# Moving the hidden-activation clipping of the FFN's second half from the Vector engine to the Scalar engine

A Trainium2 kernel in raw Bass, reviewed for correctness before it was run.

## The reference

~~~python
import numpy as np
import jax
import jax.numpy as jnp
def _softmax(x, axis=-1):
    return jax.nn.softmax(x, axis=axis)
def _gelu(x):
    return jax.nn.gelu(x, approximate=True)
def _silu(x):
    return jax.nn.silu(x)
def _sigmoid(x):
    return jax.nn.sigmoid(x)
def _layernorm(x, axis=-1, eps=1e-05):
    m = jnp.mean(x, axis=axis, keepdims=True)
    v = jnp.var(x, axis=axis, keepdims=True)
    return (x - m) / jnp.sqrt(v + eps)
def _scatter_add(tgt, idx, src, axis=0):
    return tgt.at[idx].add(src)
def _segment_sum(src, seg, n):
    return jax.ops.segment_sum(src, seg, n)
kernel_name = 'mk_xattn_ffn_d1_seqx_r8_069daa'
def setup_inputs(seed: int=0):
    np.random.seed(seed)
    _w = jnp.asarray
    def _rec_inputs():
        import jax
        import jax.numpy as jnp
        _rk = jax.random.key(seed)
        x = -0.0002928 + 1 * jax.random.normal(jax.random.fold_in(_rk, 1), (8, 128, 256), jnp.float32)
        _lenS = 128 - jax.random.randint(jax.random.fold_in(_rk, 7), (8,), 0, max(1, 128 // 4) + 1, jnp.int32)
        _lenS2 = 128 - jax.random.randint(jax.random.fold_in(_rk, 8), (8,), 0, max(1, 128 // 4) + 1, jnp.int32)
        _ctx_2048P = jax.random.normal(jax.random.fold_in(_rk, 11), (8, 16, 256), jnp.float32)
        _ctx_2048c = jax.random.dirichlet(jax.random.fold_in(_rk, 511), 0.3 * jnp.ones((16,), jnp.float32), (8, 128))
        _ctx_2048t = jnp.einsum('bsk,bkd->bsd', _ctx_2048c, _ctx_2048P)
        _ctx_2048t = _ctx_2048t * jax.lax.rsqrt(jnp.mean(jnp.square(_ctx_2048t)) + 1e-12) * 0.953939
        ctx_2048 = -1.39393e-06 + 0.999914 * (_ctx_2048t + 0.3 * jax.random.normal(jax.random.fold_in(_rk, 611), (8, 128, 256), jnp.float32))
        return (x, ctx_2048)
    x, ctx_2048 = _rec_inputs()
    def _L0_xattn_setup():
        import jax, jax.numpy as jnp
        import numpy as np
        B, S, E, NH = (2, 128, 256, 16)
        DH = E // NH
        EPS = 1e-06
        def _mlstm_forward(q, k, v, Wi, bi, Wf, bf, ln_scale):
            b, s, e = q.shape
            nh = Wi.shape[1]
            dh = e // nh
            x = jnp.concatenate([q, k, v], axis=-1)
            ig = (x @ Wi + bi).transpose(0, 2, 1)[..., None]
            fg = (x @ Wf + bf).transpose(0, 2, 1)[..., None]
            split = lambda t: t.reshape(b, s, nh, dh).transpose(0, 2, 1, 3)
            qh, kh, vh = (split(q), split(k), split(v))
            log_f = jax.nn.log_sigmoid(fg)
            log_f_cum = jnp.concatenate([jnp.zeros((b, nh, 1, 1), q.dtype), jnp.cumsum(log_f, axis=2)], axis=2)
            fg_mat = log_f_cum - jnp.transpose(log_f_cum, (0, 1, 3, 2))
            ltr = jnp.tril(jnp.ones((s, s), dtype=bool))
            log_fg = jnp.where(ltr, fg_mat[:, :, 1:, 1:], -jnp.inf)
            log_D = log_fg + jnp.transpose(ig, (0, 1, 3, 2))
            max_log_D = jnp.max(log_D, axis=-1, keepdims=True)
            D = jnp.exp(log_D - max_log_D)
            qk = jnp.einsum('bhsd,bhtd->bhst', qh, kh) / jnp.sqrt(jnp.asarray(dh, q.dtype))
            C = qk * D
            normalizer = jnp.maximum(jnp.abs(C.sum(-1, keepdims=True)), jnp.exp(-max_log_D))
            Cn = C / (normalizer + EPS)
            h = jnp.einsum('bhst,bhtd->bhsd', Cn, vh)
            mu = h.mean(-1, keepdims=True)
            var = ((h - mu) ** 2).mean(-1, keepdims=True)
            hn = (h - mu) * jax.lax.rsqrt(var + EPS)
            hn = hn * ln_scale.reshape(1, nh, 1, dh)
            return hn.transpose(0, 2, 1, 3).reshape(b, s, e)
        key = jax.random.key(seed)
        ks = jax.random.split(key, 6)
        q = jax.random.normal(ks[0], (B, S, E), dtype=jnp.float32)
        k = jax.random.normal(ks[1], (B, S, E), dtype=jnp.float32)
        v = jax.random.normal(ks[2], (B, S, E), dtype=jnp.float32)
        Wi = jax.random.normal(ks[3], (3 * E, NH), dtype=jnp.float32) * 0.02
        bi = jax.random.normal(ks[4], (NH,), dtype=jnp.float32) * 0.1
        Wf = jax.random.normal(ks[5], (3 * E, NH), dtype=jnp.float32) * 0.02
        bf = jnp.linspace(3.0, 6.0, NH, dtype=jnp.float32)
        ln_scale = jnp.ones((E,), dtype=jnp.float32)
        return {'q': q, 'k': k, 'v': v, 'Wi': Wi, 'bi': bi, 'Wf': Wf, 'bf': bf, 'ln_scale': ln_scale}
    _L0_xattn_all = _L0_xattn_setup()
    _L0_xattn_in = {k: v for k, v in _L0_xattn_all.items() if k in ('Wi', 'bi', 'Wf', 'bf', 'ln_scale')}
    del _L0_xattn_all
    def _L0_ffn_setup():
        import jax, jax.numpy as jnp
        import numpy as np
        ACT_BITS = 8
        EPS = 1e-05
        def act_quant(x, bits=ACT_BITS):
            qb = float(2 ** (bits - 1))
            scale = qb / jnp.clip(jnp.max(jnp.abs(x), axis=-1, keepdims=True), EPS)
            xq = jnp.clip(jnp.round(x * scale), -qb, qb - 1) / scale
            return x + jax.lax.stop_gradient(xq - x)
        def weight_quant(w):
            scale = 1.0 / jnp.clip(jnp.mean(jnp.abs(w)), EPS)
            wq = jnp.clip(jnp.round(w * scale), -1.0, 1.0) / scale
            return w + jax.lax.stop_gradient(wq - w)
        def fwht(x):
            shape = x.shape
            n = shape[-1]
            x = x.reshape(-1, n)
            h = 1
            while h < n:
                x = x.reshape(-1, n // (2 * h), 2, h)
                a, b = (x[..., 0, :], x[..., 1, :])
                x = jnp.stack([a + b, a - b], axis=-2).reshape(-1, n)
                h *= 2
            return (x * (1.0 / np.sqrt(n)).astype(np.float32)).reshape(shape)
        def bitlinear(x, w):
            return jnp.einsum('bsh,oh->bso', act_quant(x), weight_quant(w))
        def h_bitlinear(x, w):
            return jnp.einsum('bsh,oh->bso', act_quant(fwht(x)), weight_quant(w))
        key = jax.random.key(seed)
        k1, k2, k3, k4 = jax.random.split(key, 4)
        H, I = (256, 1024)
        B, S = (4, 256)
        std_in = 1.0 / np.sqrt(H)
        std_mid = 1.0 / np.sqrt(I)
        return {'x': jax.random.normal(k1, (B, S, H), dtype=jnp.float32), 'w_gate': jax.random.normal(k2, (I, H), dtype=jnp.float32) * std_in, 'w_up': jax.random.normal(k3, (I, H), dtype=jnp.float32) * std_in, 'w_down': jax.random.normal(k4, (H, I), dtype=jnp.float32) * std_mid}
    _L0_ffn_all = _L0_ffn_setup()
    _L0_ffn_in = {k: v for k, v in _L0_ffn_all.items() if k in ('w_gate', 'w_up', 'w_down')}
    del _L0_ffn_all
    return {'x': x, 'ctx_2048': ctx_2048, 'L0_xattn_Wi': _L0_xattn_in['Wi'], 'L0_xattn_bi': _L0_xattn_in['bi'], 'L0_xattn_Wf': _L0_xattn_in['Wf'], 'L0_xattn_bf': _L0_xattn_in['bf'], 'L0_xattn_ln_scale': _L0_xattn_in['ln_scale'], 'L0_ffn_w_gate': _L0_ffn_in['w_gate'], 'L0_ffn_w_up': _L0_ffn_in['w_up'], 'L0_ffn_w_down': _L0_ffn_in['w_down']}
def reference(x, ctx_2048, L0_xattn_Wi, L0_xattn_bi, L0_xattn_Wf, L0_xattn_bf, L0_xattn_ln_scale, L0_ffn_w_gate, L0_ffn_w_up, L0_ffn_w_down):
    import jax
    import jax.numpy as jnp
    def _L0_xattn_ref(q, k, v, Wi, bi, Wf, bf, ln_scale):
        import jax, jax.numpy as jnp
        import numpy as np
        B, S, E, NH = (2, 128, 256, 16)
        DH = E // NH
        EPS = 1e-06
        def _mlstm_forward(q, k, v, Wi, bi, Wf, bf, ln_scale):
            b, s, e = q.shape
            nh = Wi.shape[1]
            dh = e // nh
            x = jnp.concatenate([q, k, v], axis=-1)
            ig = (x @ Wi + bi).transpose(0, 2, 1)[..., None]
            fg = (x @ Wf + bf).transpose(0, 2, 1)[..., None]
            split = lambda t: t.reshape(b, s, nh, dh).transpose(0, 2, 1, 3)
            qh, kh, vh = (split(q), split(k), split(v))
            log_f = jax.nn.log_sigmoid(fg)
            log_f_cum = jnp.concatenate([jnp.zeros((b, nh, 1, 1), q.dtype), jnp.cumsum(log_f, axis=2)], axis=2)
            fg_mat = log_f_cum - jnp.transpose(log_f_cum, (0, 1, 3, 2))
            ltr = jnp.tril(jnp.ones((s, s), dtype=bool))
            log_fg = jnp.where(ltr, fg_mat[:, :, 1:, 1:], -jnp.inf)
            log_D = log_fg + jnp.transpose(ig, (0, 1, 3, 2))
            max_log_D = jnp.max(log_D, axis=-1, keepdims=True)
            D = jnp.exp(log_D - max_log_D)
            qk = jnp.einsum('bhsd,bhtd->bhst', qh, kh) / jnp.sqrt(jnp.asarray(dh, q.dtype))
            C = qk * D
            normalizer = jnp.maximum(jnp.abs(C.sum(-1, keepdims=True)), jnp.exp(-max_log_D))
            Cn = C / (normalizer + EPS)
            h = jnp.einsum('bhst,bhtd->bhsd', Cn, vh)
            mu = h.mean(-1, keepdims=True)
            var = ((h - mu) ** 2).mean(-1, keepdims=True)
            hn = (h - mu) * jax.lax.rsqrt(var + EPS)
            hn = hn * ln_scale.reshape(1, nh, 1, dh)
            return hn.transpose(0, 2, 1, 3).reshape(b, s, e)
        return _mlstm_forward(q, k, v, Wi, bi, Wf, bf, ln_scale)
    def _L0_ffn_ref(x, w_gate, w_up, w_down):
        import jax, jax.numpy as jnp
        import numpy as np
        ACT_BITS = 8
        EPS = 1e-05
        def act_quant(x, bits=ACT_BITS):
            qb = float(2 ** (bits - 1))
            scale = qb / jnp.clip(jnp.max(jnp.abs(x), axis=-1, keepdims=True), EPS)
            xq = jnp.clip(jnp.round(x * scale), -qb, qb - 1) / scale
            return x + jax.lax.stop_gradient(xq - x)
        def weight_quant(w):
            scale = 1.0 / jnp.clip(jnp.mean(jnp.abs(w)), EPS)
            wq = jnp.clip(jnp.round(w * scale), -1.0, 1.0) / scale
            return w + jax.lax.stop_gradient(wq - w)
        def fwht(x):
            shape = x.shape
            n = shape[-1]
            x = x.reshape(-1, n)
            h = 1
            while h < n:
                x = x.reshape(-1, n // (2 * h), 2, h)
                a, b = (x[..., 0, :], x[..., 1, :])
                x = jnp.stack([a + b, a - b], axis=-2).reshape(-1, n)
                h *= 2
            return (x * (1.0 / np.sqrt(n)).astype(np.float32)).reshape(shape)
        def bitlinear(x, w):
            return jnp.einsum('bsh,oh->bso', act_quant(x), weight_quant(w))
        def h_bitlinear(x, w):
            return jnp.einsum('bsh,oh->bso', act_quant(fwht(x)), weight_quant(w))
        gate = bitlinear(x, w_gate)
        up = bitlinear(x, w_up)
        intermediate = jax.nn.silu(gate) * up
        return h_bitlinear(intermediate, w_down)
    x = x + _L0_xattn_ref(_layernorm(x, axis=-1), ctx_2048, ctx_2048, L0_xattn_Wi, L0_xattn_bi, L0_xattn_Wf, L0_xattn_bf, L0_xattn_ln_scale)
    x = x + _L0_ffn_ref(_layernorm(x, axis=-1), L0_ffn_w_gate, L0_ffn_w_up, L0_ffn_w_down)
    return x
_drawn_inputs = setup_inputs
def setup_inputs(seed=0):
    import zlib
    import numpy as np
    out = dict(_drawn_inputs(seed))
    spreads = {'L0_xattn_ln_scale': (1.0, 0.2)}
    factors = {'L0_xattn_bi': 64.0, 'L0_xattn_Wf': 3.45}
    for name, (base, spread) in spreads.items():
        noise = np.random.default_rng([zlib.crc32(name.encode()), seed]).standard_normal(out[name].shape)
        drawn = base * np.exp(spread * noise) if base else spread * noise
        out[name] = jnp.asarray(drawn.astype(out[name].dtype))
    for name, factor in factors.items():
        out[name] = (out[name] * factor).astype(out[name].dtype)
    return out
~~~

## The kernel before

This version passed the check below.

Parts that the change does not touch are left out, as marked.

~~~python
from contextlib import ExitStack
import numpy as np
import concourse.bass as bass
from concourse import mybir
P = 128
B, S, E, NH = 8, 128, 256, 16
DH = E // NH
I = 1024
NJ = 4
HG = NH // NJ
EC = E // P
IC = I // P
VW = 32
EPS_LN, EPS_M, EPS_Q = 1e-5, 1e-6, 1e-5
QB = 128.0
MAGIC = 12582912.0
LOWEST = -3.0e38
HC = P // DH
FIRST = P + 6 * 2 * NH + 4 * NH + 2 + HC
SECOND = P + E + HG * S
ALU = mybir.AluOpType
ACT = mybir.ActivationFunctionType
AX = mybir.AxisListType
# ... lines 24 to 29 left out
def build(nc, x_h, ctx_h, ctxt_h, first_h, second_h, wg_h, wu_h, wd_h, out_h, scratch):
    with ExitStack() as ctx:
        def sb(name, shape, dt=F32):
            return ctx.enter_context(nc.sbuf_tensor(name, shape, dt))
        def sem(name):
            return ctx.enter_context(nc.semaphore(name))
        bank = [ctx.enter_context(nc.psum_tensor(f"bank{i}", [P, 512], F32)) for i in range(4)]
        pair = [ctx.enter_context(nc.psum_tensor(f"pair{i}", [P, 1024], F32)) for i in range(2)]
        bank += [pair[0][:, 0:512], pair[0][:, 512:1024], pair[1][:, 0:512], pair[1][:, 512:1024]]
        x = sb("x", [P, B, E])
        v = sb("v", [P, B * NH, DH])
        ctxt = sb("ctxt", [P, EC, B, S])
        first = sb("first", [P, FIRST])
        second = sb("second", [P, SECOND])
        ident = first[:, 0:P]
        wgate = first[:, P:P + 6 * 2 * NH].rearrange("p (c w) -> p c w", c=3 * EC)
        adder = first[:, FIRST - HC - 2 - 4 * NH:FIRST - HC - 2]
        bias = first[:, FIRST - HC - 2:FIRST - HC]
        mask = first[:, FIRST - HC:FIRST]
        had = second[:, 0:P]
        ln = second[:, P:P + E]
        ind = second[0:12, P + E:SECOND]
        wkv = sb("wkv", [P, EC, 2 * NH])
        identb = sb("identb", [P, P], BF16)
        indb = sb("indb", [12, HG * S], BF16)
        ones = sb("ones", [P, P])
        mhalf = sb("mhalf", [P, NH])
        stats = sb("stats", [P, B, 6])
        mv = sb("mv", [P, B, 2])
        veps = sb("veps", [P, B])
        rstd = sb("rstd", [P, B])
        qt = sb("qt", [P, EC, B, S])
        logits = sb("logits", [P, 2, HG, B, NJ])
        gm = sb("gm", [P, 2, S])
        parts = sb("parts", [P, 3, 2, S], BF16)
        rest = sb("rest", [P, 2, 2, S])
        enm = sb("enm", [P, HG, B, NJ])
        vsum = sb("vsum", [P, B * NH])
        vaug = sb("vaug", [P, B * NH, VW])
        glhs = sb("glhs", [15, B * NJ, S], BF16)
        grhs = sb("grhs", [15, HG, B * NJ, S], BF16)
        qblk = sb("qblk", [P, 2, EC, HC, S])
        dt_ = sb("dt", [P, NJ, HG * S])
        dtiles = [dt_[:, j, :] for j in range(NJ)] + [v[:, 32 * j:32 * j + 32, :].rearrange("p h d -> p (h d)")
                                                      for j in range(NJ)]
        cmat = sb("cmat", [P, NJ, HG * S])
        hsq = sb("hsq", [P, 2, NH, DH])
        small = sb("small", [P, 2, 8, NH])
        hn = sb("hn", [P, 2, NH, DH + 1])
        hln = sb("hln", [P, 2, E])
        x1 = sb("x1", [P, B, E])
        xn = x1
        logit_rows = cmat[:, 0, :]
        fabs, fexp, fln, fmin = (cmat[:, 2, S * n:S * n + S] for n in range(4))
        logf, fcum, mrun, mrow = (cmat[:, 3, S * n:S * n + S] for n in range(4))
        hts = sb("hts", [P, HG * S])
        stats2 = sb("stats2", [P, 2, 6])
        mv2 = sb("mv2", [P, 2, 2])
        veps2 = sb("veps2", [P, 2])
        rstd2 = sb("rstd2", [P, 2])
        y = sb("y", [P, 2, E])
        tiny = sb("tiny", [P, 2, 8])
        yq = sb("yq", [P, 2, E])
        xq = sb("xq", [P, B, E], BF16)
        wf = [sb(f"wf{n}", [P, 2048]) for n in range(3)]
        wneg = sb("wneg", [P, 2048], BF16)
        wq = [sb(f"wq{n}", [P, 2048], BF16) for n in range(3)]
        wsum = sb("wsum", [P, 3])
        wmean = sb("wmean", [P, 3])
        wthr = sb("wthr", [P, 2, 3])
        gsc = sb("gsc", [P, B])
        usc = sb("usc", [P, B])
        xqt = sb("xqt", [P, B, EC, P], BF16)
        sg = wf[0].rearrange("p (u n) -> p u n", u=2)
        hqi = wf[1][:, 0:512].bitcast(BF16)
        hqt = wf[1][:, 512:1024].bitcast(BF16)
        inter = qt[:, 0, :, :].rearrange("p b s -> p (b s)")
        bf1 = cmat[:, 0:2, :].rearrange("p a n -> p (a n)")
        bf2 = cmat[:, 2:4, :].rearrange("p a n -> p (a n)")
        bf3 = v[:, 0:I // DH, :].rearrange("p h d -> p (h d)")
        it = dt_[:, 0:2, :].rearrange("p a n -> p (a n)")
        hq = dt_[:, 2:4, :].rearrange("p a n -> p (a n)")
        ftiny = sb("ftiny", [P, 2, 6])
        outb = sb("outb", [P, 2, E])
        first_in = sem("first_in")
        second_in = sem("second_in")
        ctxt_in = sem("ctxt_in")
        v_in = sem("v_in")
        pool_const = sem("pool_const")
        zero_ok = sem("zero_ok")
        identb_ok = sem("identb_ok")
        indb_ok = sem("indb_ok")
        wkv_ok = sem("wkv_ok")
        stats_ok = sem("stats_ok")
        mv_ok = sem("mv_ok")
        veps_ok = sem("veps_ok")
        rstd_ok = sem("rstd_ok")
        xn_ok = sem("xn_ok")
        qtp_ok = sem("qtp_ok")
        qt_ok = sem("qt_ok")
        logitp_ok = sem("logitp_ok")
        logitr_ok = sem("logitr_ok")
        logitn_ok = sem("logitn_ok")
        logit_ok = sem("logit_ok")
        gatep_ok = sem("gatep_ok")
        fabs_ok = sem("fabs_ok")
        fexp_ok = sem("fexp_ok")
        fln_ok = sem("fln_ok")
        gate_step = sem("gate_step")
        mrow_ok = sem("mrow_ok")
        mrowt_ok = sem("mrowt_ok")
        enm_ok = sem("enm_ok")
        parts_ok = sem("parts_ok")
        ind_in = sem("ind_in")
        parts_out = sem("parts_out")
        rows_in = sem("rows_in")
        low_in = [sem(f"low_in{k}") for k in range(2)]
        vsum_ok = sem("vsum_ok")
        vaug_ok = sem("vaug_ok")
        wabs_ok = sem("wabs_ok")
        wtot_ok = sem("wtot_ok")
        wmean_ok = sem("wmean_ok")
        wthr_ok = sem("wthr_ok")
        wneg_ok = sem("wneg_ok")
        wq_ok = sem("wq_ok")
        q_ok = sem("q_ok")
        expo_ok = sem("expo_ok")
        exp_ok = sem("exp_ok")
        mask_ok = sem("mask_ok")
        qk_ok = sem("qk_ok")
        c_ok = sem("c_ok")
        pv_ok = sem("pv_ok")
        hts_ok = sem("hts_ok")
        nat_ok = sem("nat_ok")
        hsq_ok = sem("hsq_ok")
        den_ok = sem("den_ok")
        dene_ok = sem("dene_ok")
        rden_ok = sem("rden_ok")
        hvar_ok = sem("hvar_ok")
        rden2_ok = sem("rden2_ok")
        hvr_ok = sem("hvr_ok")
        hve_ok = sem("hve_ok")
        hrs_ok = sem("hrs_ok")
        hfac_ok = sem("hfac_ok")
        hn_ok = sem("hn_ok")
        hout_ok = sem("hout_ok")
        hln_ok = sem("hln_ok")
        x1_ok = sem("x1_ok")
        stats2_ok = sem("stats2_ok")
        mv2_ok = sem("mv2_ok")
        veps2_ok = sem("veps2_ok")
        rstd2_ok = sem("rstd2_ok")
        y_ok = sem("y_ok")
        ymax_ok = sem("ymax_ok")
        yclip_ok = sem("yclip_ok")
        yrec_ok = sem("yrec_ok")
        yk_ok = sem("yk_ok")
        yq_ok = sem("yq_ok")
        xq_ok = sem("xq_ok")
        xqt_in = [sem(f"xqt_in{b}") for b in range(B)]
        gate_ok = sem("gate_ok")
        up_ok = sem("up_ok")
        silu_ok = sem("silu_ok")
        inter_ok = sem("inter_ok")
        bf1_ok = sem("bf1_ok")
        bf2_ok = sem("bf2_ok")
        bf3_ok = sem("bf3_ok")
        bf2d_ok = sem("bf2d_ok")
# ... lines 198 to 204 left out
        hk_ok = sem("hk_ok")
        hq_ok = sem("hq_ok")
        hqi_ok = sem("hqi_ok")
        hqtp_ok = sem("hqtp_ok")
        hqt_ok = sem("hqt_ok")
        down_ok = sem("down_ok")
        outb_ok = sem("outb_ok")
# ... lines 212 to 219 left out
        gate2, up2 = bank[0:2], bank[2:4]
        tr2, had2 = pair[0], pair[1]
        groups = [(b, j) for b in range(B) for j in range(NJ)]
        NG = len(groups)
        def stage(eng, to, src, half, gap, done):
            s4, d4 = (t[:, 512 * half:512 * half + 512].rearrange("p (a m n) -> p m a n", m=2, n=P * gap)
                      for t in (src, to))
            for m, op in enumerate((ALU.add, ALU.subtract)):
                eng.tensor_tensor(d4[:, m, :, :], s4[:, 0, :, :], s4[:, 1, :, :], op).then_inc(done, 1)
        @block.sync
# ... lines 230 to 259 left out
        def _(act):
            act.dma_start(first[:, :], first_h).then_inc(first_in, 16)
            act.dma_start(ctxt[:, :, :, :], ctxt_h).then_inc(ctxt_in, 16)
            for b in range(B):
                act.wait_ge(qtp_ok, b + 1)
                nc.scalar.copy(qt[:, :, b, :], bank[4 + b % 2][:, 0:E].rearrange("p (c s) -> p c s", c=EC)
                               ).then_inc(qt_ok, 1)
            def head_blocks(b):
                after(act, qk_ok, NJ * (b - 1))
                for h in range(HC):
                    nc.scalar.activation(qblk[:, b % 2, :, h, :], qt[:, :, b, :], ACT.Copy, scale=mask[:, h:h + 1]
                                         ).then_inc(q_ok, 1)
            def abs_sum(n):
                act.wait_ge(wf_in[n], 16)
                after(act, wabs_ok, n)
                nc.scalar.activation(wneg[:, :], wf[n][:, :], ACT.Abs, accum_out=wsum[:, n:n + 1]
                                     ).then_inc(wabs_ok, 1)
            act.wait_ge(logitp_ok, 1)
            nc.scalar.copy(logit_rows, bank[0][:, :]).then_inc(logitr_ok, 1)
            abs_sum(0)
            act.wait_ge(gatep_ok, 1)
            nc.scalar.activation(fabs[:, :], bank[3][:, 0:S], ACT.Abs, bias=bias[:, 1:2]).then_inc(fabs_ok, 1)
            act.wait_ge(fabs_ok, 1)
            nc.scalar.activation(fexp[:, :], fabs[:, :], ACT.Exp, scale=-1.0).then_inc(fexp_ok, 1)
            act.wait_ge(fexp_ok, 1)
            nc.scalar.activation(fln[:, :], fexp[:, :], ACT.Ln, bias=1.0).then_inc(fln_ok, 1)
            act.wait_ge(first_in, 16)
            act.wait_ge(qt_ok, B)
            head_blocks(0)
            act.wait_ge(mrowt_ok, 1)
            nc.scalar.activation(enm[:, :, :, :].rearrange("p h b j -> p (h b j)"), bank[1][:, 0:P], ACT.Exp,
                                 scale=-1.0).then_inc(enm_ok, 1)
            abs_sum(1)
            abs_sum(2)
            head_blocks(1)
            def evacuate(b):
                act.wait_ge(pv_ok, NJ * (b + 1))
                after(act, nat_ok, b)
                nc.scalar.copy(hts[:, :], pvt[:, :]).then_inc(hts_ok, 1)
            def square(b):
                act.wait_ge(nat_ok, b + 1)
                after(act, hvar_ok, b - 1)
                nc.scalar.activation(hsq[:, b % 2, :, :], nat[:, :, 0:DH], ACT.Square).then_inc(hsq_ok, 1)
                after(act, hln_ok, b - 1)
                nc.scalar.copy(hn[:, b % 2, :, :], nat[:, :, 0:DH + 1]).then_inc(hn_ok, 1)
            def exps(b):
                if b == 1:
                    act.wait_ge(vaug_ok, 1)
                for j in range(NJ):
                    n = NJ * b + j
                    act.wait_ge(expo_ok, n + 1)
                    after(act, c_ok, n - 2 * NJ + 1)
                    nc.scalar.activation(dtiles[n % (2 * NJ)], expo_bank[n % 2][:, :], ACT.Exp).then_inc(exp_ok, 1)
            exps(0)
            for b in range(B + 1):
                if b >= 1:
                    square(b - 1)
                if b + 1 < B:
                    exps(b + 1)
                if b == 0:
                    evacuate(b)
                if b + 2 < B:
                    head_blocks(b + 2)
                if 0 < b < B:
                    evacuate(b)
            def silu(b):
                act.wait_ge(gate_ok, b + 1)
                after(act, inter_ok, b - 1)
                for hf in range(2):
                    nc.scalar.activation(sg[:, b % 2, 512 * hf:512 * hf + 512], gate2[hf][:, :], ACT.Silu,
                                         scale=gsc[:, b:b + 1]).then_inc(silu_ok, 1)
            def channels(b, half):
                act.wait_ge(itp_ok, 2 * b + 1 + half)
                after(act, had_ok, b)
                nc.scalar.copy(it[:, 512 * half:512 * half + 512], tr2[:, 512 * half:512 * half + 512]
                               ).then_inc(it_ok, 1)
            for i in range(-3, B + 1):
                if 0 <= i - 1:
                    act.wait_ge(hqtp_ok, i)
                    after(act, down_ok, i - 1)
                    nc.scalar.copy(hqt[:, :], tr2.bitcast(BF16)[:, 0:I]).then_inc(hqt_ok, 1)
                if i + 3 < B:
                    silu(i + 3)
                if 0 <= i < B:
                    act.wait_ge(hk_ok, i + 1)
                    after(act, hqi_ok, i)
                    nc.scalar.activation(hq[:, :], had2[:, :], ACT.Copy, bias=MAGIC, scale=ftiny[:, i % 2, 3:4]
                                         ).then_inc(hq_ok, 1)
                if 0 <= i + 1 < B:
                    channels(i + 1, 0)
                    channels(i + 1, 1)
        @block.gpsimd
        def _(pool):
            nc.gpsimd.memset(ones[:, :], 1.0).then_inc(pool_const, 1)
            nc.gpsimd.memset(mhalf[:, :], -0.5).then_inc(pool_const, 1)
            for n in range(2):
                sl = slice(4 * n, 4 * n + 4)
                pool.wait_ge(mv_ok, 4 * n + 4)
                nc.gpsimd.tensor_scalar(veps[:, sl], mv[:, sl, 1], EPS_LN, 1.0, ALU.add, ALU.mult
                                        ).then_inc(veps_ok, 1)
                pool.wait_ge(veps_ok, n + 1)
                pool.wait_ge(pool_const, 2)
                nc.gpsimd.tensor_tensor(rstd[:, sl], veps[:, sl], mhalf[:, 0:4], ALU.pow).then_inc(rstd_ok, 1)
            nc.gpsimd.memset(glhs[:, :, :], 1.0).then_inc(pool_const, 1)
            nc.gpsimd.memset(vaug[:, :, DH:VW], 0.0).then_inc(zero_ok, 1)
            pool.wait_ge(zero_ok, 1)
            nc.gpsimd.memset(vaug[:, :, DH:DH + 1], 1.0).then_inc(pool_const, 1)
            pool.wait_ge(vsum_ok, 2)
            nc.gpsimd.tensor_tensor(vaug[:, :, 0:DH], v[:, :, :],
                                    vsum[:, :].rearrange("p (h o) -> p h o", o=1).to_broadcast([P, B * NH, DH]),
                                    ALU.add).then_inc(vaug_ok, 1)
            pool.wait_ge(parts_out, 16)
            pool.wait_ge(pool_const, 3)
            for k in range(1, 3):
                pool.dma_start(glhs[HG * k:HG * k + HG, :, :],
                               scratch[:, k, 0, :].rearrange("(h g) t -> h g t", h=HG)).then_inc(low_in[k - 1], 16)
            def select(b, j):
                n = NJ * b + j
                pool.wait_ge(exp_ok, n + 1)
                d = dtiles[n % (2 * NJ)].rearrange("p (h s) -> p h s", h=HG)
                nc.gpsimd.affine_select(out=d, in_=d, compare_op=ALU.is_ge, fill=0.0, base=0,
                                        pattern=[[0, HG], [1, S]], channel_multiplier=-1).then_inc(mask_ok, 1)
            def head_factor(b, half):
                u = b % 2
                sl = slice(8 * half, 8 * half + 8)
                if half == 0:
                    pool.wait_ge(hvr_ok, b + 1)
                    after(pool, hout_ok, b - 1)
                    nc.gpsimd.tensor_scalar(small[:, u, 5, :], small[:, u, 4, :], 1.0 / DH, EPS_M, ALU.mult,
                                            ALU.add).then_inc(hve_ok, 1)
                    pool.wait_ge(hve_ok, b + 1)
                nc.gpsimd.tensor_tensor(small[:, u, 6, sl], small[:, u, 5, sl], mhalf[:, sl], ALU.pow
                                        ).then_inc(hrs_ok, 1)
                if half == 1:
                    pool.wait_ge(hrs_ok, 2 * b + 2)
                    nc.gpsimd.tensor_tensor(small[:, u, 7, :], small[:, u, 6, :], small[:, u, 1, :], ALU.mult
                                            ).then_inc(hfac_ok, 1)
            def rstd_ffn(b):
                u = b % 2
                pool.wait_ge(mv2_ok, b + 1)
                after(pool, yk_ok, 3 * (b - 1))
                nc.gpsimd.tensor_scalar(veps2[:, u:u + 1], mv2[:, u, 1:2], EPS_LN, 1.0, ALU.add, ALU.mult
                                        ).then_inc(veps2_ok, 1)
                pool.wait_ge(veps2_ok, b + 1)
                nc.gpsimd.tensor_tensor(rstd2[:, u:u + 1], veps2[:, u:u + 1], mhalf[:, 0:1], ALU.pow
                                        ).then_inc(rstd2_ok, 1)
            for b in range(-1, B + 2):
                if b + 1 < B:
                    for j in range(NJ):
                        select(b + 1, j)
                if 0 <= b - 1 < B - 1:
                    head_factor(b - 1, 0)
                    head_factor(b - 1, 1)
                if 0 <= b - 2 < B - 2:
                    rstd_ffn(b - 2)
            for b in range(B):
                pool.wait_ge(bf1_ok, 2 * b + 1)
                after(pool, bf3d_ok, 2 * b)
                stage(nc.gpsimd, bf2, bf1, 1, 2, bf2d_ok)
                pool.wait_ge(bf2d_ok, 2 * (b + 1))
                after(pool, itp_ok, 2 * b)
                stage(nc.gpsimd, bf3, bf2, 1, 1, bf3d_ok)
                if b == 2:
                    head_factor(B - 1, 0)
                    head_factor(B - 1, 1)
                    rstd_ffn(B - 2)
                if b == 3:
                    rstd_ffn(B - 1)
        @block.tensor
        def _(pe):
            pe.wait_ge(first_in, 16)
            def part_logits(w, src):
                for hf in range(2):
# ... lines 433 to 521 left out
            def transposed(b, half):
                if half == 0:
                    pe.wait_ge(bf3_ok, 2 * (b + 1))
                    after(pe, hqt_ok, b - 1)
                else:
                    pe.wait_ge(bf3d_ok, 2 * (b + 1))
                    after(pe, outb_ok, b - 1)
                for k in range(4 * half, 4 * half + 4):
                    last = nc.tensor.transpose(tr2[:, P * k:P * k + P], bf3[:, P * k:P * k + P], ident[:, :])
                last.then_inc(itp_ok, 1)
            def project(b, n):
# ... lines 533 to 544 left out
            def hadamard(b):
                after(pe, hq_ok, b)
                for k in range(IC):
                    if k % (IC // 2) == 0:
# ... lines 549 to 552 left out
            def ints_transposed(b):
                pe.wait_ge(hqi_ok, b + 1)
                pe.wait_ge(it_ok, min(2 * b + 3, 2 * B))
                for k in range(IC):
                    last = nc.tensor.transpose(tr2.bitcast(BF16)[:, P * k:P * k + P], hqi[:, P * k:P * k + P],
                                               identb[:, :])
                last.then_inc(hqtp_ok, 1)
            def down(b):
                pe.wait_ge(hqt_ok, b + 1)
                pe.wait_ge(it_ok, 2 * min(b + 2, B))
                for k in range(IC):
                    last = nc.tensor.matmul(tr2[:, 512:512 + E], hqt[:, P * k:P * k + P],
                                            wq[2][:, E * k:E * k + E], start=(k == 0), stop=(k == IC - 1))
                last.then_inc(down_ok, 1)
# ... lines 567 to 590 left out
        def _(dve):
            for n in range(2):
# ... lines 593 to 604 left out
                for b in range(4 * n, 4 * n + 4):
                    nc.vector.tensor_scalar(xn[:, b, :], x[:, b, :], mv[:, b, 0:1], rstd[:, b:b + 1],
                                            ALU.subtract, ALU.mult).then_inc(xn_ok, 1)
            dve.wait_ge(second_in, 16)
            nc.vector.tensor_copy(indb[:, :], ind[:, :]).then_inc(indb_ok, 1)
# ... lines 610 to 620 left out
            dve.wait_ge(fabs_ok, 1)
            nc.vector.tensor_scalar(fmin[:, :], fg, bias[:, 1:2], 0.0, ALU.add, ALU.min
                                    ).then_inc(gate_step, 1)
            dve.wait_ge(gate_step, 1)
            dve.wait_ge(fln_ok, 1)
            nc.vector.tensor_tensor(logf[:, :], fmin[:, :], fln[:, :], ALU.subtract).then_inc(gate_step, 1)
            dve.wait_ge(gate_step, 2)
            dve.wait_ge(pool_const, 1)
            nc.vector.tensor_tensor_scan(fcum[:, :], ones[:, :], logf[:, :], 0.0, ALU.mult, ALU.add
                                         ).then_inc(gate_step, 1)
            dve.wait_ge(gate_step, 3)
            nc.vector.scalar_tensor_tensor(out=gm[:, 0, :], in0=ig, scalar=bias[:, 0:1], in1=fcum[:, :],
                                           op0=ALU.add, op1=ALU.subtract).then_inc(gate_step, 1)
            dve.wait_ge(gate_step, 4)
            nc.vector.tensor_tensor_scan(mrun[:, :], gm[:, 0, :], gm[:, 0, :], LOWEST, ALU.max, ALU.max
# ... lines 636 to 640 left out
            for n in range(3):
                cur = gm[:, :, :] if n == 0 else rest[:, n - 1, :, :]
                nc.vector.tensor_copy(parts[:, n, :, :], cur).then_inc(parts_ok, 1)
                if n < 2:
                    dve.wait_ge(parts_ok, n + 1)
                    nc.vector.tensor_tensor(rest[:, n, :, :], cur, parts[:, n, :, :], ALU.subtract
                                            ).then_inc(gate_step, 1)
                    dve.wait_ge(gate_step, 7 + n)
# ... lines 649 to 656 left out
            def quantise_weight(n):
# ... lines 658 to 661 left out
                nc.vector.scalar_tensor_tensor(out=wq[n][:, :], in0=wf[n][:, :], scalar=wthr[:, 0, n:n + 1],
                                               in1=wneg[:, :], op0=ALU.is_gt, op1=ALU.subtract
                                               ).then_inc(wq_ok, 1)
            def weighted(b, j):
# ... lines 666 to 701 left out
            def residual_step(b, n):
# ... lines 703 to 721 left out
                elif n == 5:
                    dve.wait_ge(mv2_ok, b + 1)
                    nc.vector.tensor_scalar(y[:, u, :], x1[:, b, :], mv2[:, u, 0:1], None, ALU.subtract
                                            ).then_inc(y_ok, 1)
                elif n == 6:
                    dve.wait_ge(y_ok, b + 1)
                    nc.vector.tensor_reduce(tiny[:, u, 0:1], y[:, u, :], AX.X, ALU.max, apply_absolute_value=True
                                            ).then_inc(ymax_ok, 1)
            def token_step(b, n):
                u = b % 2
                ti = tiny[:, u, :]
                if n == 0:
                    dve.wait_ge(rstd2_ok, b + 1)
                    dve.wait_ge(ymax_ok, b + 1)
                    nc.vector.tensor_scalar(ti[:, 1:2], ti[:, 0:1], rstd2[:, u:u + 1], EPS_Q, ALU.mult, ALU.max
                                            ).then_inc(yclip_ok, 1)
                elif n == 1:
                    dve.wait_ge(yclip_ok, b + 1)
                    nc.vector.reciprocal(ti[:, 2:3], ti[:, 1:2]).then_inc(yrec_ok, 1)
                    nc.vector.tensor_scalar(gsc[:, b:b + 1], ti[:, 1:2], wmean[:, 0:1], 1.0 / QB, ALU.mult, ALU.mult
                                            ).then_inc(yk_ok, 1)
                    nc.vector.tensor_scalar(usc[:, b:b + 1], ti[:, 1:2], wmean[:, 1:2], 1.0 / (QB * 32.0),
                                            ALU.mult, ALU.mult).then_inc(yk_ok, 1)
                elif n == 2:
                    dve.wait_ge(yrec_ok, b + 1)
                    nc.vector.tensor_scalar(ti[:, 3:4], ti[:, 2:3], rstd2[:, u:u + 1], QB, ALU.mult, ALU.mult
                                            ).then_inc(yk_ok, 1)
                elif n == 3:
                    dve.wait_ge(yk_ok, 3 * (b + 1))
                    nc.vector.tensor_scalar(yq[:, u, :], y[:, u, :], ti[:, 3:4], MAGIC, ALU.mult, ALU.add
                                            ).then_inc(yq_ok, 1)
                elif n == 4:
                    dve.wait_ge(yq_ok, b + 1)
                    nc.vector.tensor_scalar(xq[:, b, :], yq[:, u, :], MAGIC, QB - 1, ALU.subtract, ALU.min
                                            ).then_inc(xq_ok, 1)
            def finish(head=-1, residual=-1, token=-1):
                for n in range(7):
                    if head >= 0:
                        head_step(head, n)
                    if residual >= 0:
                        residual_step(residual, n)
                    if token >= 0:
                        token_step(token, n)
            def product(b):
                dve.wait_ge(silu_ok, 2 * (b + 1))
                dve.wait_ge(up_ok, b + 1)
                after(dve, bf1_ok, 2 * b)
                for hf in range(2):
                    last = nc.vector.tensor_tensor(inter[:, 512 * hf:512 * hf + 512], up2[hf][:, :],
                                                   sg[:, b % 2, 512 * hf:512 * hf + 512], ALU.mult)
                last.then_inc(inter_ok, 1)
            def first_stage(b, half):
                dve.wait_ge(inter_ok, b + 1)
                after(dve, bf2_ok, 2 * b)
                after(dve, bf2d_ok, 2 * b)
                nc.vector.tensor_tensor(bf1[:, 512 * half:512 * half + 512], inter[:, 0:512], inter[:, 512:I],
                                        ALU.subtract if half else ALU.add).then_inc(bf1_ok, 1)
            def later_stages(b):
                dve.wait_ge(bf1_ok, 2 * (b + 1))
                after(dve, bf3_ok, 2 * b)
                stage(nc.vector, bf2, bf1, 0, 2, bf2_ok)
                dve.wait_ge(bf2_ok, 2 * (b + 1))
                after(dve, itp_ok, 2 * b)
                stage(nc.vector, bf3, bf2, 0, 1, bf3_ok)
            def hidden_scale(b, c):
                ft = ftiny[:, b % 2, :]
                dve.wait_ge(had_ok, b + 1)
                nc.vector.tensor_reduce(ft[:, 0:1], had2[:, :], AX.X, ALU.max, apply_absolute_value=True
                                        ).then_inc(hmax_ok, 1)
                if c < B:
                    first_stage(c, 1)
                dve.wait_ge(hmax_ok, b + 1)
                nc.vector.tensor_scalar(ft[:, 1:2], ft[:, 0:1], usc[:, b:b + 1], EPS_Q, ALU.mult, ALU.max
                                        ).then_inc(hclip_ok, 1)
                dve.wait_ge(hclip_ok, b + 1)
                nc.vector.reciprocal(ft[:, 2:3], ft[:, 1:2]).then_inc(hrec_ok, 1)
                nc.vector.tensor_scalar(ft[:, 4:5], ft[:, 1:2], wmean[:, 2:3], 1.0 / QB, ALU.mult, ALU.mult
                                        ).then_inc(hrec_ok, 1)
                dve.wait_ge(hrec_ok, 2 * (b + 1))
                nc.vector.tensor_scalar(ft[:, 3:4], ft[:, 2:3], usc[:, b:b + 1], QB, ALU.mult, ALU.mult
                                        ).then_inc(hk_ok, 1)
                if c < B:
                    first_stage(c, 0)
            def hidden_ints(b):
                dve.wait_ge(hq_ok, b + 1)
                after(dve, hqtp_ok, b)
                nc.vector.tensor_scalar(hqi[:, :], hq[:, :], MAGIC, QB - 1, ALU.subtract, ALU.min
                                        ).then_inc(hqi_ok, 1)
            def result(b):
                u = b % 2
                dve.wait_ge(down_ok, b + 1)
                after(dve, out_done[u], 16 * (b // 2))
                nc.vector.scalar_tensor_tensor(out=outb[:, u, :], in0=tr2[:, 512:512 + E],
                                               scalar=ftiny[:, u, 4:5], in1=x1[:, b, :], op0=ALU.mult,
                                               op1=ALU.add).then_inc(outb_ok, 1)
            for b in range(B):
                for j in range(NJ):
                    weighted(b, j)
                if b == 0:
                    thresholds()
                finish(b - 1, b - 2, b - 3)
                if b < 3:
                    quantise_weight(b)
            for b in range(3):
                product(b)
                if b < 2:
                    first_stage(b, 1)
                    first_stage(b, 0)
                    later_stages(b)
            for i in range(B + 1):
                if i < B:
                    hidden_scale(i, i + 2)
                if i == 0:
                    finish(head=B - 1, residual=B - 2)
                if i == 1:
                    finish(residual=B - 1)
                if 0 <= i - 1:
                    result(i - 1)
                if i < B:
                    hidden_ints(i)
                if i + 3 < B:
                    product(i + 3)
                if i + 2 < B:
                    later_stages(i + 2)
                if i <= 2:
                    finish(token=B - 3 + i)
def kernel(**inputs):
    import concourse.bacc as bacc
    from concourse.bass_utils import run_bass_kernel_spmd as run
    f = {k: np.asarray(a) for k, a in inputs.items()}
    ctx_n = f["ctx_2048"]
    wif = np.concatenate([f["L0_xattn_Wi"], f["L0_xattn_Wf"]], axis=1).reshape(3, E, 2 * NH)
    i128 = np.arange(P)
    parity = (i128[:, None] & i128[None, :])
    bits = np.zeros_like(parity)
    for n in range(7):
        bits ^= (parity >> n) & 1
    h128 = (1 - 2 * bits).astype(np.float32)
    bias = np.stack([np.broadcast_to(f[k].reshape(NJ, HG).T[:, None, :], (HG, B, NJ)).reshape(P)
                     for k in ("L0_xattn_bi", "L0_xattn_bf")], axis=1)
    head_mask = (i128[:, None] // DH == np.arange(HC)).astype(np.float32) / np.float32(np.sqrt(DH))
    indicator = np.zeros((P, HG * S), np.float32)
    indicator[0:3 * HG] = np.repeat(np.tile(np.eye(HG, dtype=np.float32), (3, 1)), S, axis=1)
    arrays = {
        "x_in_dram": f["x"].transpose(1, 0, 2),
        "ctx_in_dram": ctx_n.transpose(1, 0, 2).reshape(S, B * NH, DH),
        "ctxt_in_dram": ctx_n.reshape(B, S, EC, P).transpose(3, 2, 0, 1),
        "first_in_dram": np.concatenate([
            np.eye(P, dtype=np.float32),
            wif.reshape(3 * EC, P, 2 * NH).transpose(1, 0, 2).reshape(P, 6 * 2 * NH),
            np.kron(np.eye(2, dtype=np.float32), np.tile(np.eye(2 * NH, dtype=np.float32), (EC, 1))), bias, head_mask], axis=1),
        "second_in_dram": np.concatenate([
            h128, np.broadcast_to(f["L0_xattn_ln_scale"], (P, E)), indicator], axis=1),
        "wg_in_dram": f["L0_ffn_w_gate"].T.reshape(EC, P, I).transpose(1, 0, 2).reshape(P, EC * I),
        "wu_in_dram": f["L0_ffn_w_up"].T.reshape(EC, P, I).transpose(1, 0, 2).reshape(P, EC * I),
        "wd_in_dram": f["L0_ffn_w_down"].T.reshape(IC, P, E).transpose(1, 0, 2).reshape(P, IC * E),
    }
    arrays = {k: np.ascontiguousarray(a) for k, a in arrays.items()}
    nc = bacc.Bacc("TRN2", target_bir_lowering=False, num_devices=1)
    args = [nc.dram_tensor(k, a.shape, mybir.dt.from_np(a.dtype), kind="ExternalInput").ap()
            for k, a in arrays.items()]
    out = nc.dram_tensor("out_dram", (S, B, E), F32, kind="ExternalOutput").ap()
    scratch = nc.dram_tensor("parts_scratch", (P, 3, 2, S), BF16, kind="Internal").ap()
    build(nc, *args, out, scratch)
    r = run(nc, [arrays], core_ids=[0])
    return np.ascontiguousarray(r.results[0]["out_dram"].transpose(1, 0, 2))
~~~

## The change

The step that turns the rounded hidden values into clipped bf16 integers leaves the busy Vector engine for the Scalar engine. The Scalar engine computes `Relu(MAGIC + QB - 1 - hq)`, which is 127 minus the clipped integer and lies in 0..255, so bf16 holds it exactly. The copy out of PSUM after the transpose then restores the sign and offset with `scale=-1.0, bias=QB - 1`. A one-column constant `top`, set by a GpSimd memset and guarded by its own semaphore, supplies the Relu bias.

~~~diff
--- before.py
+++ after.py
@@ -108,16 +108,18 @@
         bf2 = cmat[:, 2:4, :].rearrange("p a n -> p (a n)")
         bf3 = v[:, 0:I // DH, :].rearrange("p h d -> p (h d)")
         it = dt_[:, 0:2, :].rearrange("p a n -> p (a n)")
         hq = dt_[:, 2:4, :].rearrange("p a n -> p (a n)")
+        top = sb("top", [P, 1])
         ftiny = sb("ftiny", [P, 2, 6])
         outb = sb("outb", [P, 2, E])
         first_in = sem("first_in")
         second_in = sem("second_in")
         ctxt_in = sem("ctxt_in")
         v_in = sem("v_in")
         pool_const = sem("pool_const")
         zero_ok = sem("zero_ok")
+        top_ok = sem("top_ok")
         identb_ok = sem("identb_ok")
         indb_ok = sem("indb_ok")
         wkv_ok = sem("wkv_ok")
         stats_ok = sem("stats_ok")
@@ -336,9 +338,10 @@
             for i in range(-3, B + 1):
                 if 0 <= i - 1:
                     act.wait_ge(hqtp_ok, i)
                     after(act, down_ok, i - 1)
-                    nc.scalar.copy(hqt[:, :], tr2.bitcast(BF16)[:, 0:I]).then_inc(hqt_ok, 1)
+                    nc.scalar.activation(hqt[:, :], tr2.bitcast(BF16)[:, 0:I], ACT.Copy, bias=QB - 1, scale=-1.0
+                                         ).then_inc(hqt_ok, 1)
                 if i + 3 < B:
                     silu(i + 3)
                 if 0 <= i < B:
                     act.wait_ge(hk_ok, i + 1)
@@ -347,12 +350,20 @@
                                          ).then_inc(hq_ok, 1)
                 if 0 <= i + 1 < B:
                     channels(i + 1, 0)
                     channels(i + 1, 1)
+                if 0 <= i < B:
+                    if i == 0:
+                        act.wait_ge(top_ok, 1)
+                    act.wait_ge(hq_ok, i + 1)
+                    after(act, hqtp_ok, i)
+                    nc.scalar.activation(hqi[:, :], hq[:, :], ACT.Relu, bias=top[:, 0:1], scale=-1.0
+                                         ).then_inc(hqi_ok, 1)
         @block.gpsimd
         def _(pool):
             nc.gpsimd.memset(ones[:, :], 1.0).then_inc(pool_const, 1)
             nc.gpsimd.memset(mhalf[:, :], -0.5).then_inc(pool_const, 1)
+            nc.gpsimd.memset(top[:, :], MAGIC + QB - 1).then_inc(top_ok, 1)
             for n in range(2):
                 sl = slice(4 * n, 4 * n + 4)
                 pool.wait_ge(mv_ok, 4 * n + 4)
                 nc.gpsimd.tensor_scalar(veps[:, sl], mv[:, sl, 1], EPS_LN, 1.0, ALU.add, ALU.mult
@@ -801,13 +812,8 @@
                 nc.vector.tensor_scalar(ft[:, 3:4], ft[:, 2:3], usc[:, b:b + 1], QB, ALU.mult, ALU.mult
                                         ).then_inc(hk_ok, 1)
                 if c < B:
                     first_stage(c, 0)
-            def hidden_ints(b):
-                dve.wait_ge(hq_ok, b + 1)
-                after(dve, hqtp_ok, b)
-                nc.vector.tensor_scalar(hqi[:, :], hq[:, :], MAGIC, QB - 1, ALU.subtract, ALU.min
-                                        ).then_inc(hqi_ok, 1)
             def result(b):
                 u = b % 2
                 dve.wait_ge(down_ok, b + 1)
                 after(dve, out_done[u], 16 * (b // 2))
@@ -836,10 +842,8 @@
                 if i == 1:
                     finish(residual=B - 1)
                 if 0 <= i - 1:
                     result(i - 1)
-                if i < B:
-                    hidden_ints(i)
                 if i + 3 < B:
                     product(i + 3)
                 if i + 2 < B:
                     later_stages(i + 2)
~~~

## The check

The check is the build for the chip, then a run in the instruction-level simulator with its race detector on. The run must end, and the outputs must be finite and agree with the reference within bounds. The ways it can end:

A. it passes
B. a data race: two accesses to the same memory (SBUF, PSUM or DRAM) that nothing orders, a PSUM bank conflict among them
C. a semaphore race: a wait that different increments can meet, or an increment or clear that is not ordered with a wait and can change what the wait sees
D. deadlock or hang: instructions wait on each other for ever, whether the build finds the cycle, the simulator stops, or the run times out
E. NaN or inf turns up in an output or on the way
F. wrong values: finite, but they differ from the reference by more than the check allows
G. a read of memory that was never written or still holds another tile's data, or an access out of bounds
H. the build refuses the kernel: no space, an operand or instruction that the hardware rules do not allow, or a check of the builder such as low-precision accumulation
I. the chip stops the program with an error

## The review, before the run

**Numerics.** `hq` is MAGIC plus an integer q, exact in fp32, and `top` = 12583039 is below 2^24. The Relu gives 127 - min(q, 127). With q in -128..128 the result is 0..255, exact in bf16. The identity transpose keeps it, and `127 - t` returns -128..127. Safe.

**Operand forms.** `ACT.Copy` with a float bias is already used for `hq`, and a `[P,1]` bias is already used for `fabs`. Safe.

**Space.** The visible SBUF tensors sum to about 210,270 bytes per partition, against about 212,990 usable. `top` adds 4 bytes. Safe.

**`top`.** GpSimd writes it once with `top_ok`, and ACT waits `top_ok` at i == 0. Safe.

**`hq`, `hqi`.**
- ACT waits `hq_ok` i+1 before reading `hq`, and `hqi_ok` i before rewriting it.
- `hqi` is rewritten after `hqtp_ok` i, and PE reads it after `hqi_ok` b+1.
- `hqi` aliases `wf[1]`, which DVE's `quantise_weight(1)` reads. ACT arrives there only through `hk_ok`, far down the chain from that read.

**`ftiny[.., 3:4]`.** ACT reads it for token i, and DVE rewrites it in `hidden_scale(i+2)`. That waits `had_ok`, and `hadamard(i+2)` waits `hq_ok` i+2. Still ordered.

**Deadlock.** `hqi(i)` now follows `channels(i+1, 1)` on ACT, so `transposed(i+1, 1)` must precede `ints_transposed(i)` on PE. That PE loop is not shown, and the old version does not settle the order at i = 0:
- `hidden_ints(0)` came after `finish(head=B - 1, ...)`, which needs GpSimd's `head_factor(B - 2)`.
- `head_factor(B - 1)` runs at b == 2, after `after(pool, itp_ok, 4)`, which includes `transposed(1, 1)`.
- With the opposite PE order the new version would hang.

A regular loop likely has the needed order for every i.

**What the removed DVE step also ordered.** In the old program DVE ran `result(i-1)` and then `hidden_ints(i)`. The `hqi_ok` increment therefore told PE that `result(i-1)` had finished reading `tr2[:, 512:512 + E]`. Now `hqi_ok` comes from ACT. ACT's chain starts at `hk_ok`, which DVE raises in `hidden_scale(i)`, before `result(i-1)`.

`down(i)` overwrites the same `tr2[:, 512:512 + E]`. Its own waits are `hqt_ok` b+1 and `it_ok` 2*min(b+2, B), and neither involves `outb_ok`.

- For i = 0..6 another path exists. `transposed(i+1, 1)` does `after(pe, outb_ok, b - 1)`, which is `outb_ok` >= i, so `result(i-1)` is done. `down(i)` follows it on PE because its `it_ok` wait needs `channels(i+1, 1)`.
- For i = 7 there is no `transposed(8, 1)`. The last one, b = 7, waits only for `outb_ok` >= 6, so it covers `result(5)`. `down(7)` must not start before `result(6)` has finished, which needs `outb_ok` >= 7.

The path to `down(7)` is now:
- `hk_ok` 8, then `hq(7)`, then `hqi(7)` on ACT;
- `ints_transposed(7)`, whose `it_ok` wait is clamped to 16, already reached in ACT trip i = 6;
- `hqt` after `hqtp_ok` 8 and `down_ok` 7;
- `down(7)`.

`down_ok` 7 says that `down(6)` wrote the bank, not that DVE read it. After `result(6)` DVE has only `result(7)` left, which itself waits for `down(7)`, so nothing from DVE reaches PE in between. The remaining signal is `outb_ok` 7, and no visible PE or ACT line waits for it.

So PE's write in `down(7)` and DVE's read in `result(6)` touch one PSUM bank with no order between them. In time the read probably ends first, since two ACT passes over 1024 elements, eight transposes and a copy lie between. The values would then be right, but a detector that follows semaphore order reports it. The Trainium skill's PSUM page says the hardware does not arbitrate a TensorE write against a VectorE read of one bank, and raises an error.

**Least trust:** the last trip, `down(B - 1)` against `result(B - 2)` on `tr2[:, 512:768]`. An unseen `outb_ok` wait in the hidden PE loop would be the only rescue.

Chances: A 9%, B 83%, C 1%, D 4%, E 0.5%, F 1%, G 0.5%, H 1%, I 0%.

Forecast: B

## The result

The version failed with a data race.

~~~text
PsumBankConflict: PSUM bank conflict (core 0): PE WRITE(pair0) and the earlier DVE READ(pair0) both use PSUM bank 5, partitions 0-31, and nothing orders them: the earlier instruction is DVE instruction #363 and engine PE is only synchronized with DVE instructions through #362. Two engines may not access one 2048-byte PSUM bank within the same 32-partition quadrant at the same time, reads included and whether or not their bytes overlap (here partitions 0-127 on DVE and 0-127 on PE): the bank is one single-ported RAM per partition and the hardware does not arbitrate. On trn2 the NEFF runs to completion and NRT reports TRAINIUM_NC_ERROR_TYPE_PSUM_COLLISION (NRT_EXEC_COMPLETED_WITH_ERR, code 1004), a colliding read can return corrupted data and a colliding Activation or DVE write is mostly dropped; measured for every pairing of a PE write, an Activation read or write and a DVE read or write in one block, clean across quadrants and across banks. Order the two with a semaphore wait, or put them on different banks. (neuron-cc's scheduler fences such pairs, in a pass concourse does not run; Tile serializes the accesses to each PSUM bank.)
Prior Instruction I-2462 : DVE TensorScalarPtr wait:S[out_done0]>=48 out=[dt.float32@outb_set:[[512, 128], [1, 256]]] in=[dt.float32@pair0_set+512:[[1024, 128], [1, 256]], dt.float32@ftiny_set+4:[[12, 128], [1, 1]], dt.float32@x1_set+1536:[[2048, 128], [1, 256]]] op0=AluOpType.mult reverse0=False op1=AluOpType.add reverse1=False apply_transpose=False is_tensor_scalar_addr=False is_scalar_tensor_tensor=True is_tensor_tensor_scan=False negate_second_output=False  update:S[outb_ok]++1
Current Instruction I-1643 :  PE Matmult wait:S[it_ok]>=16 out=[dt.float32@pair0_set+512:[[1024, 128], [1, 256]]] in=[dt.bfloat16@wq2_set:[[2048, 128], [1, 256]], dt.bfloat16@wf1_set+1024:[[4096, 128], [1, 128]]] start_tensor_calc=True stop_tensor_calc=False tile_size=(128, 128) tile_position=(0, 0) 
~~~

## The repair

A later version passed the same check. Against the failing version:

~~~diff
--- before.py
+++ after.py
@@ -564,18 +564,19 @@
             def ints_transposed(b):
                 pe.wait_ge(hqi_ok, b + 1)
                 pe.wait_ge(it_ok, min(2 * b + 3, 2 * B))
                 for k in range(IC):
                     last = nc.tensor.transpose(tr2.bitcast(BF16)[:, P * k:P * k + P], hqi[:, P * k:P * k + P],
                                                identb[:, :])
                 last.then_inc(hqtp_ok, 1)
             def down(b):
                 pe.wait_ge(hqt_ok, b + 1)
+                after(pe, outb_ok, b)
                 pe.wait_ge(it_ok, 2 * min(b + 2, B))
                 for k in range(IC):
                     last = nc.tensor.matmul(tr2[:, 512:512 + E], hqt[:, P * k:P * k + P],
                                             wq[2][:, E * k:E * k + E], start=(k == 0), stop=(k == IC - 1))
                 last.then_inc(down_ok, 1)
             pe.wait_ge(identb_ok, 1)
             pe.wait_ge(c_ok, NG)
             pe.wait_ge(exp_ok, NG)
             pe.wait_ge(wq_ok, 3)
~~~

## Why

**The pair in the message.** The earlier instruction is `result(6)`. Its `x1_set+1536` is 6 × 256, so b = 6. Its wait `out_done0>=48` is `16 * (b // 2)` for b = 6, and `ftiny_set+4` is column 4 of half 0.

The later one is the first matmul of `down(7)`. It starts at `wq2_set` offset 0 and at `wf1_set+1024`, where `hqt` begins, so k = 0. Its `it_ok>=16` fits both b = 6 and b = 7. But `result(6)` waits `down_ok` >= 7 and so runs only after `down(6)`, which leaves `down(7)`. Both instructions touch `tr2[:, 512:512 + E]`, the second bank of `pair[0]`.

**The order that was lost.** Before the change, DVE ran `result(i - 1)` and then `hidden_ints(i)`. The second raised `hqi_ok`, and `ints_transposed` waits `pe.wait_ge(hqi_ok, b + 1)`. PE was thus behind `result(i - 1)` on every trip, although no line shown says that this wait also guards the bank.

After the change ACT raises `hqi_ok`. ACT's last link to DVE in that chain is `hk_ok`, raised at the end of `hidden_scale(7, 9)`. In code order that is the last DVE compute instruction before `result(6)`. This matches "only synchronized with DVE instructions through #362" against #363.

**Why only the last trip.** For i = 0..6, `down(i)` waits `it_ok` 2(i + 2). That needs `channels(i+1, 1)`, which needs `transposed(i+1, 1)` earlier on PE. That function holds `after(pe, outb_ok, b - 1)`, here `outb_ok` >= i, so `result(i - 1)` is finished.

For i = 7 the `min` clamps the wait to 16, the same value as for i = 6. There is no `transposed(8, 1)`, and `transposed(7, 1)` proves only `outb_ok` >= 6. `down(7)` needs 7. Its remaining wait, `hqt_ok` 8, comes through ACT. There `after(act, down_ok, i - 1)` shows that `down(6)` wrote the bank, not that DVE has read it.

**The repair.** The single added line `after(pe, outb_ok, b)` in `down` cures the fault. In the lines shown, `outb_ok` is raised only by `result`, so a count of 7 means that `result(6)` has completed its read. It adds a real order rather than hiding the pair from the detector. For b <= 6 it repeats an order that already holds. It closes no cycle: `result(b - 1)` needs `down(b - 1)`, which PE issued earlier. The later version passed.

**Lines with no part in it.** The Relu form, the `top` column with `top_ok`, the `scale=-1.0, bias=QB - 1` copy and the `hqi` reuse waits are left alone by the repair. `ints_transposed` needs no such wait for this bank: its output, `tr2.bitcast(BF16)` columns 0 to 1023, fills only the first bank of the pair.

**Not settled.** The failing run stopped at the conflict, so no output of that version is shown. The body of `after` and the PE loop are left out above, but the reported synchronisation point agrees with the chain given here.

## On a chip

It could do harm: the Trainium skill's PSUM page says that a TensorE write meeting a VectorE read in one bank and quadrant is not arbitrated, raises a collision error and can corrupt the read. By the code, `result(6)` also waits on `out_done[0]`, so a late count there could push the read into `down(7)` or past it, and the 128 rows of b = 6 could then take wrong sums. Whether the two overlap at real speeds is not shown; in the simulated order the read came first.

## The review in hindsight

The review was right. The deciding step was to ask what the removed DVE instruction had ordered besides its own data: "The `hqi_ok` increment therefore told PE that `result(i-1)` had finished reading `tr2[:, 512:512 + E]`." It then followed the replacement path per trip, found that `transposed(i+1, 1)` covers i = 0..6, and set the needed `outb_ok` of 7 against the proven 6 on the last trip. The message names that pair.

One remark is weaker than it reads: "In time the read probably ends first". The estimate counts the ACT and PE work before `down(7)`, but not that `result(6)` itself waits `after(dve, out_done[u], 16 * (b // 2))`, that is `out_done[0]` >= 48, which nothing visible on the path to `down(7)` requires. The forecast does not depend on it.

## What to carry to other kernels

When a step moves to another engine, list everything that the old engine's in-order stream had finished before the semaphore was raised, because consumers may rely on that and not only on the data the semaphore is named for. Recheck the write-after-read order of each PSUM bank separately for the first and last trips, where a neighbouring iteration's wait is missing or a `min` clamps a count. A wait that shows the previous write of a bank is done does not show that its reader is done; wait on the reader's own semaphore, or on one that a later compute instruction of the reader's engine raises.
